# A change to a kernel

A Trainium2 kernel in Tile. Each change is traced through the code before it is run; then its result is given, and at the end why.

## The inputs

From the reference program:

~~~python
kernel_name = 'mk_gnn_preln_d4_gnn_r16_3c1c4b'
~~~

The reference program's inputs, by name, type and shape:

~~~text
x: float32 [3125, 128]
src: int32 [100000]
dst: int32 [100000]
edge_type_16: int32 [100000]
edge_weight: float32 [100000]
L0_gnn_W1: float32 [128, 128]
L0_gnn_a_src1: float32 [4, 32]
L0_gnn_a_dst1: float32 [4, 32]
L0_gnn_b1: float32 [128]
L0_gnn_W2: float32 [128, 128]
L0_gnn_a_src2: float32 [4, 32]
L0_gnn_a_dst2: float32 [4, 32]
L0_gnn_b2: float32 [128]
L1_gnn_weights: float32 [4, 128, 128]
L2_gnn_Wself1: float32 [128, 128]
L2_gnn_Wneigh1: float32 [128, 128]
L2_gnn_b1: float32 [128]
L2_gnn_Wself2: float32 [128, 128]
L2_gnn_Wneigh2: float32 [128, 128]
L2_gnn_b2: float32 [128]
L2_gnn_Wself3: float32 [128, 128]
L2_gnn_Wneigh3: float32 [128, 128]
L2_gnn_b3: float32 [128]
L2_gnn_Wskip1: float32 [128, 128]
L2_gnn_Wskip2: float32 [128, 128]
L2_gnn_g1: float32 [128]
L2_gnn_beta1: float32 [128]
L2_gnn_g2: float32 [128]
L2_gnn_beta2: float32 [128]
L2_gnn_g3: float32 [128]
L2_gnn_beta3: float32 [128]
L2_gnn_a1: float32 []
L2_gnn_a2: float32 []
L2_gnn_a3: float32 []
L3_gnn_edge_emb_W: float32 [16, 32]
L3_gnn_msg_W: float32 [128, 160]
L3_gnn_msg_b: float32 [128]
L3_gnn_upd_W: float32 [128, 128]
L3_gnn_upd_b: float32 [128]
L3_gnn_ln_g: float32 [128]
L3_gnn_ln_b: float32 [128]
~~~

## The kernel

This version passes the check below. Parts that the changes do not touch are left out, as marked.

~~~python
from contextlib import ExitStack
import concourse.bass as bass
import concourse.tile as tile
from concourse import mybir
from concourse._compat import with_exitstack
F32 = mybir.dt.float32
BF16 = mybir.dt.bfloat16
I32 = mybir.dt.int32
U8 = mybir.dt.uint8
FP8 = mybir.dt.float8e4
AF = mybir.ActivationFunctionType
OP = mybir.AluOpType
AX = mybir.AxisListType
PSUM = bass.MemoryType.PSUM
DRAM = bass.MemoryType.DRAM
P = 128
N = 3125
NB = 25
NP = NB * P
TAIL = N - (NB - 1) * P
D = 128
E = 100000
ROWS = -(-E // P)
EP = ROWS * P
NT = 16
ET = 32
HEADS = 4
HC = D // HEADS
KL = 4
NBK = NB * NB
SLOTS = -(-(ROWS + NBK - 1) // 8) * 8
SLOTS3 = -(-(ROWS + NB - 1) // 8) * 8
CH = [(c * 512, min(512, NP - c * 512)) for c in range(-(-NP // 512))]
MOST = 16.0
SPREAD = 60.0
GB = 5
GN = NB // GB
GW = GB * P
F1 = HC + 1
F2 = 2 * F1
CAP = [8, 4, 3, 3] + 15 * [2] + 6 * [1]
N_SLOTS = [NB * c + NB * c % 2 for c in CAP]
BASE = [sum(N_SLOTS[:d]) * P for d in range(NB + 1)]
TABLE = BASE[NB] + 9 * NB * P
EC = 896
# ... lines 46 to 51 stand in the diff
CB = [(q, min(4, NB - q)) for q in range(0, NB, 4)]
def bc(ap, shape):
    return ap.to_broadcast(shape)
def row_bcast(ap, width):
    return bass.AP(tensor=ap.tensor, offset=ap.offset, ap=[[0, P], [1, width]])
class Gnn:
    def __init__(self, ctx, tc, a, out):
        self.tc, self.nc, self.a, self.out = tc, tc.nc, a, out
        self.const = ctx.enter_context(tc.tile_pool(name="const", bufs=1))
        self.fence = {}
        self.dram = ctx.enter_context(tc.tile_pool(name="dram", bufs=1, space=DRAM))
    def constants(self):
        nc, k = self.nc, self.const
        jp = k.tile([P, P], I32, name="jp")
        nc.gpsimd.iota(jp, pattern=[[1, P]], base=0, channel_multiplier=-1)
        self.ident = k.tile([P, P], F32, name="ident")
        nc.vector.tensor_scalar(self.ident, jp, 0.0, None, op0=OP.is_equal)
        self.ident16 = k.tile([P, P], BF16, name="ident16")
        nc.vector.tensor_copy(self.ident16, self.ident)
        self.after = k.tile([P, P], F32, name="after")
        nc.vector.tensor_scalar(self.after, jp, 0.0, None, op0=OP.is_gt)
        self.ones = k.tile([P, P], F32, name="ones")
        nc.vector.memset(self.ones, 1.0)
        self.lane = k.tile([P, P], F32, name="lane")
        nc.gpsimd.iota(self.lane, pattern=[[1, P]], base=0, channel_multiplier=0,
                       allow_small_or_imprecise_dtypes=True)
        self.part = k.tile([P, 1], F32, name="part")
        nc.gpsimd.iota(self.part, pattern=[[1, 1]], base=0, channel_multiplier=1,
                       allow_small_or_imprecise_dtypes=True)
        self.real = k.tile([P, 1], F32, name="real")
        nc.vector.tensor_scalar(self.real, self.part, float(TAIL), None, op0=OP.is_lt)
# ... lines 83 to 90 left out
    def to_block(self, pool, out, value):
        nc = self.nc
        whole = pool.tile(list(value.shape), I32, name="whole")
        nc.vector.tensor_copy(whole, value)
        nc.vector.tensor_scalar(whole, whole, 7, None, op0=OP.arith_shift_right)
        nc.vector.tensor_copy(out, whole)
    def scatter_sorted(self, work, psum, rec, key, nb, dst):
# ... lines 98 to 103 left out
        pre = psum.tile([P, 2, nb], F32, name="pre")
        nc.tensor.matmul(pre[:, 0, :], lhsT=self.after, rhs=tot, start=True, stop=True)
        nc.tensor.matmul(pre[:, 1, :], lhsT=self.ones, rhs=tot, start=True, stop=True)
        both = work.tile([P, 2, nb], F32, name="both")
        nc.vector.tensor_copy(both, pre)
        upto = work.tile([P, nb], F32, name="upto")
# ... lines 110 to 125 left out
    def wait_for(self, ins, other):
        self.tc.add_manual_dep(ins, other.name,
                               mybir.DependencyInfo(mybir.DependencyClass.Sync, mybir.DependencyReason.DATA),
                               reason="rows are in place")
    def read(self, dma, table):
        self.wait_for(dma.ins, self.fence[table.tensor.name])
    def scatter(self, dst, parts, **bounds):
# ... lines 133 to 135 left out
        for idx, rows in parts:
# ... lines 137 to 142 left out
        fence = nc.sync.dma_start(seen, dst[0:1, 0:4])
        for ins in done:
            self.wait_for(fence.ins, ins)
        self.fence[key] = fence.ins
    def sort_edges(self):
        nc, tc, a = self.nc, self.tc, self.a
        self.sorted = self.dram.tile([EP, 4], F32, name="sorted")
        halfway = self.dram.tile([EP, 4], F32, name="halfway")
        counts = self.dram.tile([NB, NB], F32, name="counts")
        with ExitStack() as s:
            work = s.enter_context(tc.tile_pool(name="sort", bufs=1))
            hot = s.enter_context(tc.tile_pool(name="hot", bufs=2))
# ... lines 155 to 188 left out
            self.count = self.slot_pool.tile([P, NBK], F32, name="count")
# ... lines 190 to 195 left out
    def slots(self, pool, work, psum, count, nb, n_slots, extra):
# ... lines 197 to 203 left out
        end = cumsum(count, "end")
# ... lines 205 to 214 left out
        s0 = work.tile([P, nb], F32, name="s0")
# ... lines 216 to 220 left out
        nc.gpsimd.iota(number, pattern=[[1, nb]], base=0, channel_multiplier=0,
                       allow_small_or_imprecise_dtypes=True)
        slot = work.tile([P, groups], F32, name="slot")
        nc.gpsimd.iota(slot, pattern=[[P, groups]], base=0, channel_multiplier=1,
                       allow_small_or_imprecise_dtypes=True)
        names = ["row", "first", "final"] + list(extra)
        got = {m: work.tile([P, groups], F32, name="of_" + m) for m in names}
# ... lines 228 to 237 left out
        row = work.tile([P, groups], I32, name="row")
        nc.vector.tensor_add(got["row"], got["row"], slot)
        nc.vector.tensor_scalar(got["row"], got["row"], float(ROWS - 1), None, op0=OP.min)
        nc.vector.tensor_copy(row, got["row"])
# ... lines 242 to 246 left out
    def spread(self, psum, out, col):
        ps = psum.tile([P, P], F32, name="spread_ps")
        self.nc.tensor.transpose(ps, bc(col, [P, P]), self.ident)
        self.nc.scalar.copy(out, ps)
    def flip(self, psum, out, block):
        ps = psum.tile([P, P], F32, name="spread_ps")
        self.nc.tensor.transpose(ps, block, self.ident)
        self.nc.scalar.copy(out, ps)
    def slot_records(self, hot, row, g):
        r = hot.tile([P, P * 4], F32, name="records")
        self.read(self.nc.gpsimd.indirect_dma_start(
            out=r, out_offset=None, in_=self.sorted.rearrange("(r e) f -> r (e f)", e=P),
            in_offset=bass.IndirectOffsetOnAxis(ap=row[:, g : g + 1], axis=0)), self.sorted)
# ... lines 260 to 271 stand in the diff
            psum = s.enter_context(tc.tile_pool(name="plan_ps", bufs=4, space=PSUM))
            db = work.tile([P, NB, NB], F32, name="db")
            nc.gpsimd.iota(db, pattern=[[P, NB], [0, NB]], base=0, channel_multiplier=0,
                           allow_small_or_imprecise_dtypes=True)
            sb = work.tile([P, NB, NB], F32, name="sb")
            nc.gpsimd.iota(sb, pattern=[[0, NB], [P, NB]], base=0, channel_multiplier=0,
                           allow_small_or_imprecise_dtypes=True)
            to = work.tile([P, NB, NB], F32, name="to")
            nc.gpsimd.iota(to, pattern=[[1, NB], [P * NB, NB]], base=0, channel_multiplier=0,
                           allow_small_or_imprecise_dtypes=True)
            flat = lambda t: t.rearrange("p a b -> p (a b)")
            row, goes_on, ends, got, _ = self.slots(
                k, work, psum, self.count, NBK, SLOTS, {"d": flat(db), "s": flat(sb), "to": flat(to)})
            nc.vector.tensor_scalar(ends, ends, -float(1 << 17), float(1 << 17), op0=OP.mult, op1=OP.add)
            nc.vector.tensor_add(got["to"], got["to"], ends)
            place = work.tile([P, 1], F32, name="place")
            nc.vector.tensor_scalar(place, self.part, float(NB), None, op0=OP.mult)
            for g in range(g1):
                at, cols = slice(g, g + 1), slice(g * P, (g + 1) * P)
                r = self.slot_records(hot, row, g)
                for f, base, table in ((0, "s", self.src_of), (1, "d", self.dst_of), (3, None, self.w_of)):
                    t = hot.tile([P, P], F32, name=f"field{f}")
                    if base:
                        nc.vector.tensor_scalar(t, r[:, :, f], got[base][:, at], None, op0=OP.subtract)
                    else:
                        nc.vector.tensor_copy(t, r[:, :, f])
                    self.flip(psum, table[:, cols], t)
                self.spread(psum, self.on_of[:, cols], goes_on[:, at])
# ... lines 300 to 321 stand in the diff
            row, goes_on, _, got, s_end = self.slots(c, work, psum, count3, NB, SLOTS3, {"d": db})
            final = work.tile([P, NB], F32, name="final3")
            nc.vector.tensor_scalar(final, s_end, -1.0, float(P), op0=OP.add, op1=OP.mult)
            nc.vector.tensor_scalar(self.last3, final, self.part, None, op0=OP.add)
            for g in range(g3):
                at, cols = slice(g, g + 1), slice(g * P, (g + 1) * P)
                r = self.slot_records(hot, row, g)
                t = hot.tile([P, P], F32, name="field_d")
                nc.vector.tensor_scalar(t, r[:, :, 1], got["d"][:, at], None, op0=OP.subtract)
                self.flip(psum, self.dst3_of[:, cols], t)
                u = hot.tile([P, P], F32, name="field_r")
                nc.vector.scalar_tensor_tensor(u, r[:, :, 0], float(NT), r[:, :, 2], op0=OP.mult, op1=OP.add)
                v = hot.tile([P, P], F32, name="from_row")
                self.flip(psum, v, u)
                nc.vector.tensor_copy(self.from3_of[:, cols], v)
                self.spread(psum, self.on3_of[:, cols], goes_on[:, at])
    def build_graph(self):
# ... lines 339 to 341 left out
        with ExitStack() as s:
            hot = s.enter_context(tc.tile_pool(name="build", bufs=3))
# ... lines 344 to 347 left out
            def parts(prev):
# ... lines 349 to 361 left out
                            ps = psum.tile([P, 2, 2 * P], F32, name="ps")
# ... lines 363 to 369 left out
    def load_graph(self, dst, b, weights=False):
        g = self.graph
        one, row = 2 * P, NB * 2 * P
        at, step = (b * one + P, P * row) if weights else (b * P * row, one)
        self.read(self.nc.sync.dma_start(dst, bass.AP(
            tensor=g.tensor, offset=g.offset + at, ap=[[row, P], [step, NB], [1, P]])), g)
    def load(self, pool, name, shape, view=None):
        t = pool.tile(shape, F32, name="w_" + name)
        v = self.a[name]
        self.nc.sync.dma_start(t, v if view is None else view(v))
        return t
    def load_row(self, pool, name, width=D):
        return self.load(pool, name, [P, width], lambda v: row_bcast(v, width))
    def normalise(self, pool, y, x, eps=1e-5):
        nc = self.nc
        mean = pool.tile([P, NB], F32, name="mean")
        nc.vector.tensor_reduce(mean, x, axis=AX.X, op=OP.add)
        nc.vector.tensor_scalar(mean, mean, 1.0 / D, None, op0=OP.mult)
        nc.vector.tensor_tensor(y, x, bc(mean[:, :, None], [P, NB, D]), op=OP.subtract)
        square = pool.tile([P, NB, D], F32, name="square")
        nc.scalar.activation(square, y, AF.Square)
        rstd = pool.tile([P, NB], F32, name="rstd")
        nc.vector.tensor_reduce(rstd, square, axis=AX.X, op=OP.add)
# ... lines 393 to 397 left out
        for row, op in ((gain, OP.mult), (shift, OP.add)):
            self.nc.vector.tensor_tensor(y, y, bc(row[:, None, :], [P, NB, D]), op=op)
    def normal_relu(self, pool, y):
        with self.tc.tile_pool(name="norm", bufs=1) as tmp:
            self.normalise(tmp, y, self.x)
            self.nc.vector.tensor_scalar(y, y, 0.0, None, op0=OP.max)
    def copy(self, i, out, in_):
        if i % 2:
            self.nc.vector.tensor_copy(out, in_)
        else:
            self.nc.scalar.copy(out, in_)
    def to_features(self, psum, out, y):
        for i, (q, n) in enumerate(CB):
            ps = psum.tile([P, 4, P], F32, name="ps4")
# ... lines 412 to 414 left out
    def to_nodes(self, psum, y, x, use=None):
        for i, (q, n) in enumerate(CB):
            ps = psum.tile([P, 4, P], F32, name="ps4")
# ... lines 418 to 425 left out
            ps = psum.tile([P, 4, P], F32, name="ps4")
# ... lines 427 to 433 left out
            ps = psum.tile([P, 4, P], F32, name="ps4")
# ... lines 435 to 437 left out
    def gather_sum(self, stream, psum, y, weights=False):
        nc = self.nc
        ps = psum.tile([P, len(CH), 512], F32, name="ps_sum")
# ... lines 441 to 448 left out
    def survey_graph(self):
# ... lines 450 to 452 left out
        self.inv_col = self.const.tile([P, NB], F32, name="inv_col")
        with ExitStack() as s:
            one = s.enter_context(tc.tile_pool(name="survey", bufs=1))
            stream = s.enter_context(tc.tile_pool(name="survey_g", bufs=3))
# ... lines 457 to 636 left out
    def layer2(self):
        nc, tc = self.nc, self.tc
        with ExitStack() as s:
# ... lines 640 to 649 left out
            def sage(out, yT, i):
# ... lines 651 to 659 left out
                with tc.tile_pool(name="l2_norm", bufs=1) as tmp:
# ... lines 661 to 684 left out
    def layer3(self):
# ... lines 686 to 689 left out
        with ExitStack() as s:
            one = s.enter_context(tc.tile_pool(name="l3", bufs=1))
            h = one.tile([P, NB, D], F32, name="l3_h")
            hT = one.tile([P, NP], F32, name="l3_hT")
            updT = one.tile([D, D], F32, name="updT")
            upd_b, gain, shift = (self.load_row(one, f"L3_gnn_{m}") for m in ("upd_b", "ln_g", "ln_b"))
            with ExitStack() as s2:
                tmp = s2.enter_context(tc.tile_pool(name="l3_w", bufs=1))
                rows = s2.enter_context(tc.tile_pool(name="l3_rows", bufs=3))
                psum = s2.enter_context(tc.tile_pool(name="l3_ps", bufs=4, space=PSUM))
# ... lines 700 to 705 left out
                msgT = tmp.tile([D, D], F32, name="msgT")
                typeT = tmp.tile([ET, D], F32, name="typeT")
                embT = tmp.tile([ET, NT, P], F32, name="embT")
                for out, w, n, m in ((msgT, msg[:, :D], D, D), (updT, upd, D, D), (typeT, msg[:, D:], ET, D),
                                     (embT, emb, ET, NT)):
                    ps = psum.tile([P, 4, P], F32, name="ps4")
# ... lines 712 to 716 left out
                    ps = psum.tile([P, 4, P], F32, name="ps4")
# ... lines 718 to 727 left out
            with ExitStack() as s2:
                hot = s2.enter_context(tc.tile_pool(name="l3_hot", bufs=3))
                acc_pool = s2.enter_context(tc.tile_pool(name="l3_acc", bufs=3))
                psum = s2.enter_context(tc.tile_pool(name="l3_ps2", bufs=6, space=PSUM))
                prev = acc_pool.tile([P, D], F32, name="acc3_0", bufs=1)
                nc.vector.memset(prev, 0.0)
                for k0 in range(0, SLOTS3, per):
                    oh = hot.tile([P, per, P], F32, name="oh3")
# ... lines 736 to 739 left out
                    for j in range(per):
                        k = k0 + j
                        nc.gpsimd.indirect_dma_start(
                            out=m[:, j, :], out_offset=None, in_=table.rearrange("b p t f -> (b p t) f"),
                            in_offset=bass.IndirectOffsetOnAxis(ap=self.from3_of[:, k : k + 1], axis=0))
# ... lines 745 to 751 left out
            with ExitStack() as s2:
                tmp = s2.enter_context(tc.tile_pool(name="l3_end", bufs=1))
                psum = s2.enter_context(tc.tile_pool(name="l3_ps3", bufs=4, space=PSUM))
                agg = tmp.tile([P, NB, D], F32, name="agg")
                for b in range(NB):
                    nc.gpsimd.indirect_dma_start(
                        out=agg[:, b, :], out_offset=None, in_=sums.rearrange("k p f -> (k p) f"),
                        in_offset=bass.IndirectOffsetOnAxis(ap=self.last3[:, b : b + 1], axis=0))
                nc.vector.tensor_tensor(agg, agg, bc(self.inv_col[:, :, None], [P, NB, D]), op=OP.mult)
                aggT = tmp.tile([P, NP], F32, name="l3_aggT")
# ... lines 762 to 772 left out
                nc.sync.dma_start(o[(NB - 1) * P :, :], self.x[:TAIL, NB - 1, :])
class FastGnn(Gnn):
    def constants(self):
        super().constants()
        self.bad = self.const.tile([P, 3 * HEADS], F32, name="bad")
        self.nc.vector.memset(self.bad, 0.0)
    def split3(self, out, of, rest, engine=None):
        nc = self.nc
        engine = engine or nc.gpsimd
        hi, mid, lo = out
        nc.scalar.copy(hi, of)
# ... lines 784 to 796 stand in the diff
            work = s.enter_context(tc.tile_pool(name="place", bufs=1))
            hot = s.enter_context(tc.tile_pool(name="place_hot", bufs=3))
            psum = s.enter_context(tc.tile_pool(name="place_ps", bufs=1, space=PSUM))
            psum2 = s.enter_context(tc.tile_pool(name="place_ps2", bufs=2, space=PSUM))
            tile = lambda name, dt=F32: work.tile([A, EC], dt, name=name)
            rec = placed.tile([P, EK, A, FIELDS], BF16, name="rec")
            whole = E // EC
            rest = E - whole * EC
            raw = {}
            loads = (("dst", I32, NP, 0, nc.sync), ("src", I32, 0, 0, nc.scalar), ("edge_weight", F32, 0.0, 0, nc.sync),
                     ("edge_type_16", I32, 0, 0, nc.scalar), ("dst_next", I32, NP, 1, nc.sync))
# ... lines 808 to 829 left out
            db, sb, pair, unit = tile("db"), tile("sb"), tile("pair"), tile("unit")
# ... lines 831 to 844 left out
            row = psum.tile([P, P], F32, name="ps_small")
            nc.tensor.transpose(row[:, :A], bc(db[:, :1], [A, P]), self.ident[:A, :A])
            before = work.tile([A, A], F32, name="before")
# ... lines 848 to 853 left out
            cap, base, step = tile("cap"), tile("base"), tile("step")
# ... lines 855 to 866 left out
            left, wrong = tile("left"), work.tile([A, 2], F32, name="wrong")
            d0, d1 = tile("d0"), tile("d1")
# ... lines 869 to 889 left out
            lane, level = tile("lane_f"), tile("level_f")
# ... lines 891 to 902 left out
            for q, n in ((0, 4), (4, EK - 4)):
                ps = psum2.tile([P, 4, A], F32, name="ps_idx")
                for j in range(n):
                    nc.tensor.transpose(ps[:, j, :], lane[:, (q + j) * P : (q + j + 1) * P], self.ident[:A, :A])
                V.tensor_copy(idx[:, q : q + n], ps[:, :n])
            w = raw["edge_weight"]
            parts = [tile(f"w16_{i}", BF16) for i in range(3)]
            self.split3(parts, w, tile("rest"), V)
            of_i = tile("of_i", I32)
            fields = [(WT + i, p) for i, p in enumerate(parts)]
            for f, name in ((SL, "src"), (DL, "dst")):
                t = tile(f"field{f}", BF16)
# ... lines 915 to 923 stand in the diff
                    nc.tensor.transpose(ps[:, j, :], t[:, j * P : (j + 1) * P], self.ident16[:A, :A])
                nc.scalar.copy(rec[:, :, :, f], ps)
            key = self.table.tensor.name
            self.placed = []
            for c in range(ROWS):
                p, k = divmod(c, EK)
                st = nc.gpsimd.indirect_dma_start(
                    out=self.table, out_offset=bass.IndirectOffsetOnAxis(ap=idx[:, k, p : p + 1], axis=0),
                    in_=rec[:, k, p, :], in_offset=None)
                tc.declare_no_dep(st.ins, group=key, reason="each row has a place of its own")
                tc.add_to_no_dep_group(key, st.ins)
                self.placed.append(st.ins)
            sums = work.tile([A, NB], F32, name="sums")
            for d in range(NB):
                V.tensor_scalar(left, db, d + 0.5, None, op0=OP.is_lt, op1=OP.add, accum_out=sums[:, d : d + 1])
            ps = psum.tile([P, P], F32, name="ps_small")
# ... lines 940 to 964 stand in the diff
            hot = s.enter_context(tc.tile_pool(name="build_hot", bufs=2))
            out = s.enter_context(tc.tile_pool(name="build_out", bufs=2))
            psum = s.enter_context(tc.tile_pool(name="build_ps", bufs=3, space=PSUM))
            ps_keys = s.enter_context(tc.tile_pool(name="build_keys", bufs=2, space=PSUM))
            lane = one.tile([P, P, 2], BF16, name="lane16")
            nc.vector.tensor_copy(lane, bc(self.lane[:, :, None], [P, P, 2]))
            minus = one.tile([P, 1], F32, name="minus_most")
            nc.vector.memset(minus, -MOST)
            above = one.tile([P, NB * len(CB)], F32, name="above")
            for db in range(NB):
                cap = CAP[db]
                n_slots = N_SLOTS[db]
                halves = -(-n_slots // P)
                rows = n_slots // halves
                r = slots.tile([P, 2, P, FIELDS], BF16, name="slots")
                ld = nc.sync.dma_start(r[:rows, :halves], self.table[BASE[db] : BASE[db + 1]].rearrange(
                    "(a s e) f -> s a e f", a=halves, e=P))
                need = self.placed[: ENDS[db]]
                for ins in need:
                    self.wait_for(ld.ins, ins)
                tc.declare_no_dep(ld.ins, group=self.table.tensor.name, keep=need, reason="its edges are in these")
                w_out = out.tile([P, NB, P], F32, name="w_out")
                keys = ps_keys.tile([P, WT + 3, N_SLOTS[0]], BF16, name="keys")
                for a in range(halves):
# ... lines 989 to 994 stand in the diff
                    wide = [P, h, P, 2]
                    key = lambda f: bc(keys[:, f, x0 : x0 + 2 * h].rearrange("p (a b) -> p a b", b=2)[:, :, None, :], wide)
                    oh_s, oh_d = (hot.tile([P, BATCH // 2, P, 2], BF16, name=m) for m in ("oh_s", "oh_d"))
                    oh_w = hot.tile([P, 3, BATCH // 2, P, 2], BF16, name="oh_w")
                    for oh, f in ((oh_s, SL), (oh_d, DL)):
                        nc.vector.tensor_tensor(oh[:, :h], bc(lane[:, None], wide), key(f), op=OP.is_equal)
                    for t in range(3):
                        nc.vector.tensor_tensor(oh_w[:, t, :h], oh_s[:, :h], key(WT + t), op=OP.mult)
                    for x in range(k):
                        sb, c = divmod(x0 + x, cap)
# ... lines 1005 to 1010 left out
                        of = (slice(None), x // 2, slice(None), x % 2)
# ... lines 1012 to 1024 left out
    def load_graph(self, dst, b, weights=False):
        self.nc.sync.dma_start(dst.rearrange("p b s -> p (b s)"), self.weights[b])
    def attention(self, y, suffix):
        nc, tc = self.nc, self.tc
        with ExitStack() as s:
# ... lines 1030 to 1032 left out
            parts = one.tile([P, NB, HEADS, 3, F2], BF16, name="parts")
            bias = self.load_row(one, f"L0_gnn_b{suffix}")
            with ExitStack() as s2:
                tmp = s2.enter_context(tc.tile_pool(name="gat_h", bufs=1))
# ... lines 1037 to 1091 left out
            with ExitStack() as s2:
                tmp = s2.enter_context(tc.tile_pool(name="gat_r", bufs=1))
# ... lines 1094 to 1102 left out
                    rest = tmp.tile([P, GB, HEADS, F2], F32, name="rest")
                    self.split3([parts[:, at, :, i] for i in range(3)], r, rest)
            with ExitStack() as s2:
                stream = s2.enter_context(tc.tile_pool(name="gat_c", bufs=8))
# ... lines 1107 to 1127 left out
                        row = rows.tile([P, GW], F32, name="row")
# ... lines 1129 to 1163 left out
        with tc.tile_pool(name="l0", bufs=1) as one:
# ... lines 1165 to 1171 left out
    def layer1(self):
        nc, tc = self.nc, self.tc
        with ExitStack() as s:
# ... lines 1175 to 1191 left out
            with tc.tile_pool(name="l1_ps", bufs=4, space=PSUM) as psum, tc.tile_pool(name="l1_first", bufs=1) as tmp:
# ... lines 1193 to 1196 left out
            stream = s.enter_context(tc.tile_pool(name="l1_g", bufs=3))
# ... lines 1198 to 1221 left out
    def layer2(self):
        nc, tc = self.nc, self.tc
        last = 3 * D
        with ExitStack() as s:
# ... lines 1226 to 1244 left out
            def prepare(g, i):
# ... lines 1246 to 1248 left out
                    ps = psum.tile([P, 4, P], F32, name="ps_t")
# ... lines 1250 to 1268 left out
                rest = tmp.tile([P, GB, D], F32, name="rest")
                self.split3([parts[:, at, k * D : (k + 1) * D] for k in range(3)], z, rest)
            def finish(g, i):
                at = slice(g * GB, (g + 1) * GB)
                t = own[:, at]
                wide = lambda row: bc(row[:, None, :], [P, GB, D])
                each = lambda v: bc(v[:, :, None], [P, GB, D])
                mean = tmp.tile([P, GB], F32, name="mean")
                nc.vector.tensor_reduce(mean, t, axis=AX.X, op=OP.add)
                nc.vector.tensor_scalar(mean, mean, 1.0 / D, None, op0=OP.mult)
                nc.vector.tensor_tensor(t, t, each(mean), op=OP.subtract)
                square = tmp.tile([P, GB, D], F32, name="square")
                nc.scalar.activation(square, t, AF.Square)
                rstd = tmp.tile([P, GB], F32, name="rstd")
                nc.vector.tensor_reduce(rstd, square, axis=AX.X, op=OP.add)
                nc.vector.tensor_scalar(rstd, rstd, 1.0 / D, 1e-5, op0=OP.mult, op1=OP.add)
                nc.scalar.activation(rstd, rstd, AF.Sqrt)
                nc.vector.reciprocal(rstd, rstd)
                nc.vector.tensor_tensor(t, t, each(rstd), op=OP.mult)
                nc.vector.tensor_tensor(t, t, wide(rows["g", i]), op=OP.mult)
                nc.vector.tensor_tensor(t, t, wide(rows["beta", i]), op=OP.add)
                below = tmp.tile([P, GB, D], F32, name="square")
                nc.vector.tensor_scalar(below, t, 0.0, rows["a", i], op0=OP.min, op1=OP.mult)
                nc.vector.scalar_tensor_tensor(t, t, 0.0, below, op0=OP.max, op1=OP.add)
                if i < 2:
                    nc.vector.tensor_add(y[:, at], t, skip[i][:, at])
                    if i == 0:
                        nc.gpsimd.tensor_tensor(skip[1][:, at], skip[1][:, at], t, op=OP.add)
                else:
                    nc.vector.tensor_add(self.x[:, at], self.x[:, at], t)
            self.normal_relu(one, y)
            tmp = s.enter_context(tc.tile_pool(name="l2_tmp", bufs=2))
            for g in range(GN):
                prepare(g, 0)
            for i in range(3):
                n = last + (i == 0)
                ready = []
                for g in range(GN):
                    for db in range(g * GB, (g + 1) * GB):
                        ps = ps_sum.tile([P, 512], F32, name="ps_agg")
                        for sb in range(NB):
                            nc.tensor.matmul(ps[:, :n], lhsT=self.counts[:, sb, db * P : (db + 1) * P], rhs=parts[:, sb, :n],
                                             start=(sb == 0), stop=(sb == NB - 1))
                        inv = self.inv_col[:, db : db + 1]
                        if i == 0:
                            nc.vector.tensor_scalar(inv, ps[:, last : last + 1], 1.0, None, op0=OP.max)
                            nc.vector.reciprocal(inv, inv)
                        t = tmp.tile([P, D], F32, name="agg_t")
                        nc.vector.tensor_reduce(t, ps[:, :last].rearrange("p (s f) -> p f s", s=3), axis=AX.X, op=OP.add)
                        nc.vector.scalar_tensor_tensor(own[:, db, :], t, inv, own[:, db, :], op0=OP.mult, op1=OP.add)
                    finish(g, i)
                if i < 2:
# ... lines 1321 to 1326 stand in the diff
        nc.vector.tensor_reduce(got, self.bad, axis=AX.X, op=OP.add)
        whole = pool.tile([1, 1], I32, name="whole")
        with tc.tile_pool(name="general_ps", bufs=1, space=PSUM) as psum:
            ps = psum.tile([P, 1], F32, name="ps_got")
            nc.tensor.matmul(ps, lhsT=self.ones, rhs=got, start=True, stop=True)
            one = pool.tile([1, 1], F32, name="one")
            nc.vector.tensor_scalar(one, ps[:1], 0.5, None, op0=OP.is_gt)
            nc.vector.tensor_copy(whole, one)
        return nc.values_load(whole, min_val=0, max_val=1)
@with_exitstack
def kernel_body(ctx, tc, a, out):
    flag = ctx.enter_context(tc.tile_pool(name="flag", bufs=1))
    with ExitStack() as s:
        g = FastGnn(s, tc, a, out)
        g.constants()
        with ExitStack() as keep:
            with tc.tile_pool(name="placed", bufs=1) as placed:
# ... lines 1344 to 1350 stand in the diff
        g.layer3()
        general = g.is_general(flag)
    with tc.If(general > 0):
        with ExitStack() as s:
            g = Gnn(s, tc, a, out)
            g.constants()
            with tc.tile_pool(name="slots", bufs=1) as g.slot_pool:
                g.sort_edges()
# ... lines 1359 to 1395 left out
~~~

## The check

Each version is built for the chip and then run in the instruction-level simulator with its race detector on. The run must end, and the outputs must be finite and agree with the reference within bounds. A version can fail by a data race, a semaphore race, a deadlock, NaN or inf, wrong values, a read of memory that it has not written, or a refusal by the build. The simulator fills memory that was never written with NaN and refuses most reads of bytes that still belong to an earlier tile. Tile gives a tile its slot at its first write; tiles of one tag take their slots in the order in which the code first writes them, while other ready work may be reordered; a deadlock over slots is found when the kernel is built.

## Change 1, to the kernel above

~~~diff
--- before.py
+++ after.py
@@ -46,6 +46,8 @@
 EPART = -(-E // EC)
 EK = EC // P
 ENDS = [min(ROWS, int((E * min(1.0, (d + 1) * P / N) ** 0.5 + 720) / P) + 1) for d in range(NB)]
+LOW = [0] + [max(0, int((E * (d * P / N) ** 0.5 - 720) / P)) for d in range(1, NB)]
+WIDE = 4
 FIELDS = 8
 BATCH = 16
 SL, DL, WT, TYPE = 0, 1, 2, 5
@@ -260,12 +262,17 @@
         return r.rearrange("p (e f) -> p e f", f=4)
     def plan_slots(self):
         nc, tc, k = self.nc, self.tc, self.slot_pool
-        g1 = -(-SLOTS // P)
+        g1, g3 = -(-SLOTS // P), -(-SLOTS3 // P)
         self.src_of = k.tile([P, g1 * P], F32, name="src_of")
         self.dst_of = k.tile([P, g1 * P], F32, name="dst_of")
         self.w_of = k.tile([P, g1 * P], F32, name="w_of")
         self.on_of = k.tile([P, g1 * P], F32, name="on_of")
         self.to_of = k.tile([P, g1 * P], I32, name="to_of")
+        c = self.const
+        self.dst3_of = c.tile([P, g3 * P], F32, name="dst3_of")
+        self.on3_of = c.tile([P, g3 * P], F32, name="on3_of")
+        self.from3_of = c.tile([P, g3 * P], I32, name="from3_of")
+        self.last3 = c.tile([P, NB], I32, name="last3")
         with ExitStack() as s:
             work = s.enter_context(tc.tile_pool(name="plan", bufs=1))
             hot = s.enter_context(tc.tile_pool(name="plan2", bufs=2))
@@ -300,22 +307,12 @@
                 t = hot.tile([P, P], F32, name="to_row")
                 self.spread(psum, t, got["to"][:, at])
                 nc.vector.tensor_scalar(self.to_of[:, cols], t, place, None, op0=OP.add)
-        self.plan_rows()
-    def counts_of_blocks(self, pool):
-        t = pool.tile([P, NB], F32, name="count3")
-        self.nc.vector.tensor_reduce(t, self.count.rearrange("p (a b) -> p a b", b=NB), axis=AX.X, op=OP.add)
-        return t
-    def plan_rows(self):
-        nc, tc, c, g3 = self.nc, self.tc, self.const, -(-SLOTS3 // P)
-        self.dst3_of = c.tile([P, g3 * P], F32, name="dst3_of")
-        self.on3_of = c.tile([P, g3 * P], F32, name="on3_of")
-        self.from3_of = c.tile([P, g3 * P], I32, name="from3_of")
-        self.last3 = c.tile([P, NB], I32, name="last3")
         with ExitStack() as s:
             work = s.enter_context(tc.tile_pool(name="plan3", bufs=1))
             hot = s.enter_context(tc.tile_pool(name="plan4", bufs=2))
             psum = s.enter_context(tc.tile_pool(name="plan3_ps", bufs=4, space=PSUM))
-            count3 = self.counts_of_blocks(work)
+            count3 = work.tile([P, NB], F32, name="count3")
+            nc.vector.tensor_reduce(count3, self.count.rearrange("p (a b) -> p a b", b=NB), axis=AX.X, op=OP.add)
             db = work.tile([P, NB], F32, name="db3")
             nc.gpsimd.iota(db, pattern=[[P, NB]], base=0, channel_multiplier=0,
                            allow_small_or_imprecise_dtypes=True)
@@ -784,13 +781,12 @@
         engine.tensor_tensor(rest, of, hi, op=OP.subtract)
         nc.scalar.copy(mid, rest)
         engine.tensor_tensor(lo, rest, mid, op=OP.subtract)
-    def counts_of_blocks(self, pool):
-        return self.count3
     def place_edges(self, placed):
         nc, tc, a = self.nc, self.tc, self.a
         self.table = self.dram.tile([TABLE, FIELDS], BF16, name="table")
-        self.sorted = self.dram.tile([EP, 4], F32, name="sorted")
-        self.count3 = self.const.tile([P, NB], F32, name="count3")
+        self.types = self.dram.tile([1, EPART * EC], BF16, name="types")
+        self.src_of = self.const.tile([P, EPART, EK], I32, name="src_of")
+        self.dst_of = self.const.tile([P, EPART, EK], F32, name="dst_of")
         n_pair = (NB + 1) // 2
         A = EPART
         with ExitStack() as s:
@@ -915,9 +911,9 @@
                 whole_of(of_i, raw[name], OP.bitwise_and, 127)
                 nc.scalar.copy(t, of_i)
                 fields.append((f, t))
-            t = tile("field_type", BF16)
-            nc.scalar.copy(t, raw["edge_type_16"])
-            fields.append((TYPE, t))
+            t_type = tile("field_type", BF16)
+            nc.scalar.copy(t_type, raw["edge_type_16"])
+            fields.append((TYPE, t_type))
             for f, t in fields:
                 ps = psum2.tile([P, EK, A], BF16, name="ps_rec")
                 for j in range(EK):
@@ -940,25 +936,29 @@
             nc.tensor.matmul(ps[:, :NB], lhsT=self.ones[:A], rhs=sums, start=True, stop=True)
             upto = work.tile([P, NB], F32, name="upto")
             V.tensor_copy(upto, ps[:, :NB])
-            V.tensor_copy(self.count3[:, :1], upto[:, :1])
-            V.tensor_sub(self.count3[:, 1:], upto[:, 1:], upto[:, : NB - 1])
+            beyond = work.tile([P, 2, NB], F32, name="beyond")
+            V.memset(beyond, 0.0)
             for d in range(NB):
-                V.tensor_scalar(upto[:, d : d + 1], upto[:, d : d + 1], float(ENDS[d] * P), None, op0=OP.is_gt)
-            V.tensor_reduce(self.bad[:, :1], upto, axis=AX.X, op=OP.add)
-            rows = work.tile([A, EC, 4], F32, name="rows")
-            nc.scalar.copy(rows[:, :, 0], raw["src"])
-            nc.scalar.copy(rows[:, :, 1], raw["dst"])
-            nc.scalar.copy(rows[:, :, 2], raw["edge_type_16"])
-            nc.scalar.copy(rows[:, :, 3], w)
-            full = EP // EC
-            nc.sync.dma_start(self.sorted[: full * EC].rearrange("(p c) f -> p c f", c=EC), rows[:full])
-            end = nc.sync.dma_start(self.sorted[full * EC :][None], rows[full : full + 1, : EP - full * EC])
-            self.fence[self.sorted.tensor.name] = end.ins
+                V.tensor_scalar(beyond[:, 0, d : d + 1], upto[:, d : d + 1], float(ENDS[d] * P), None, op0=OP.is_gt)
+                if d >= WIDE:
+                    V.tensor_scalar(beyond[:, 1, d : d + 1], upto[:, d - 1 : d], float(LOW[d] * P), None, op0=OP.is_lt)
+            V.tensor_reduce(self.bad[:, :1], beyond.rearrange("p i d -> p (i d)"), axis=AX.X, op=OP.add)
+            nc.sync.dma_start(self.types.rearrange("o (p c) -> (o p) c", c=EC), t_type)
+            s0 = tile("s0")
+            nc.scalar.copy(s0, raw["src"])
+            for out, of in ((self.src_of, s0), (self.dst_of, d0)):
+                for q, n in ((0, 4), (4, EK - 4)):
+                    ps = psum2.tile([P, 4, A], F32, name="ps_idx")
+                    for j in range(n):
+                        nc.tensor.transpose(ps[:, j, :], of[:, (q + j) * P : (q + j + 1) * P], self.ident[:A, :A])
+                    nc.scalar.copy(out.rearrange("p a k -> p k a")[:, q : q + n], ps[:, :n])
     def build_blocks(self, counts):
         nc, tc = self.nc, self.tc
         self.inv_col = self.const.tile([P, NB], F32, name="inv_col")
         self.counts = counts.tile([P, NB, NP], FP8, name="counts8")
         self.weights = self.dram.tile([NB, P, NP], F32, name="weights")
+        self.wide = self.dram.tile([2, sum(N_SLOTS[:WIDE]) * P], BF16, name="wide")
+        self.wide_dl = self.const.tile([P, sum(N_SLOTS[:WIDE])], BF16, name="wide_dl")
         with ExitStack() as s:
             one = s.enter_context(tc.tile_pool(name="build", bufs=1))
             slots = s.enter_context(tc.tile_pool(name="build_s", bufs=2))
@@ -989,6 +989,14 @@
                     for f in range(WT + 3):
                         nc.tensor.transpose(keys[:, f, a * rows : (a + 1) * rows], r[:rows, a, :, f],
                                             self.ident16[:rows, :rows])
+                if db < WIDE:
+                    at = sum(N_SLOTS[:db])
+                    rowed = slots.tile([P, 2, 2, P], BF16, name="rowed")
+                    for i, f in enumerate((SL, TYPE)):
+                        nc.scalar.copy(rowed[:rows, i, :halves], r[:rows, :halves, :, f])
+                        nc.scalar.dma_start(self.wide[i, at * P : (at + n_slots) * P].rearrange(
+                            "(a s e) -> s a e", a=halves, e=P), rowed[:rows, i, :halves])
+                    nc.scalar.copy(self.wide_dl[:, at : at + n_slots], keys[:, DL, :n_slots])
                 for x0 in range(0, n_slots, BATCH):
                     k = min(BATCH, n_slots - x0)
                     h = k // 2
@@ -1321,6 +1329,202 @@
                     for g in range(GN):
                         prepare(g, i + 1)
             self.clear_tail()
+    def layer3(self):
+        nc, tc = self.nc, self.tc
+        V = nc.vector
+        pre = self.dram.tile([NP, D], F32, name="pre")
+        PIECE = 16
+        with ExitStack() as s:
+            one = s.enter_context(tc.tile_pool(name="l3", bufs=1))
+            h = one.tile([P, NB, D], F32, name="l3_h")
+            pre3 = one.tile([P, NB, 3, D], BF16, name="pre3")
+            type3 = one.tile([3 * ET, D], BF16, name="type3")
+            updT = one.tile([D, D], F32, name="updT")
+            upd_b, gain, shift = (self.load_row(one, f"L3_gnn_{m}") for m in ("upd_b", "ln_g", "ln_b"))
+            of32_i = one.tile([3 * ET, 1], I32, name="of32_i")
+            of32 = one.tile([3 * ET, 1], F32, name="of32")
+            nc.gpsimd.iota(of32_i, pattern=[[0, 1]], base=0, channel_multiplier=1)
+            V.tensor_scalar(of32_i, of32_i, ET - 1, None, op0=OP.bitwise_and)
+            V.tensor_copy(of32, of32_i)
+            fin = s.enter_context(tc.tile_pool(name="l3_fin", bufs=2))
+            def normal(y, x, n):
+                each = lambda v: bc(v[:, :n, None], [P, n, D])
+                mean = fin.tile([P, GB], F32, name="mean")
+                V.tensor_reduce(mean[:, :n], x, axis=AX.X, op=OP.add)
+                V.tensor_scalar(mean[:, :n], mean[:, :n], 1.0 / D, None, op0=OP.mult)
+                V.tensor_tensor(y, x, each(mean), op=OP.subtract)
+                square = fin.tile([P, GB, D], F32, name="square")[:, :n]
+                nc.scalar.activation(square, y, AF.Square)
+                rstd = fin.tile([P, GB], F32, name="rstd")
+                V.tensor_reduce(rstd[:, :n], square, axis=AX.X, op=OP.add)
+                V.tensor_scalar(rstd[:, :n], rstd[:, :n], 1.0 / D, 1e-5, op0=OP.mult, op1=OP.add)
+                nc.scalar.activation(rstd[:, :n], rstd[:, :n], AF.Sqrt)
+                V.reciprocal(rstd[:, :n], rstd[:, :n])
+                V.tensor_tensor(y, y, each(rstd), op=OP.mult)
+            with ExitStack() as s2:
+                tmp = s2.enter_context(tc.tile_pool(name="l3_w", bufs=1))
+                two = s2.enter_context(tc.tile_pool(name="l3_two", bufs=2))
+                psum = s2.enter_context(tc.tile_pool(name="l3_ps", bufs=4, space=PSUM))
+                msg = self.load(tmp, "L3_gnn_msg_W", [D, D + ET])
+                upd = self.load(tmp, "L3_gnn_upd_W", [D, D])
+                emb = self.load(tmp, "L3_gnn_edge_emb_W", [NT, ET])
+                msg_b = self.load_row(tmp, "L3_gnn_msg_b")
+                msgT = tmp.tile([D, D], F32, name="msgT")
+                typeT = tmp.tile([ET, D], F32, name="typeT")
+                embT = tmp.tile([ET, 3, ET], F32, name="embT")
+                V.memset(embT, 0.0)
+                for out, w, n, m in ((msgT, msg[:, :D], D, D), (updT, upd, D, D), (typeT, msg[:, D:], ET, D),
+                                     (embT, emb, ET, NT)):
+                    ps = psum.tile([P, 4, P], F32, name="ps4")
+                    nc.tensor.transpose(ps[:n, 0, :m], w, self.ident[:m, :m])
+                    got = ps[:n, 0, :m]
+                    if out is embT:
+                        V.tensor_copy(embT[:, :, :NT], bc(got[:, None, :], [ET, 3, NT]))
+                    else:
+                        V.tensor_copy(out, got)
+                ps = psum.tile([P, 4, P], F32, name="ps4")
+                nc.tensor.matmul(ps[: 3 * ET, 0, :], lhsT=embT.rearrange("p i t -> p (i t)"), rhs=typeT, start=True, stop=True)
+                whole, rest = (tmp.tile([3 * ET, D], F32, name=m) for m in ("whole_t", "rest_t"))
+                V.tensor_tensor(whole, ps[: 3 * ET, 0, :], msg_b[: 3 * ET], op=OP.add)
+                parts = [tmp.tile([3 * ET, D], BF16, name=f"type_part{i}") for i in range(3)]
+                self.split3(parts, whole, rest, V)
+                for i, part in enumerate(parts):
+                    V.tensor_copy(type3[i * ET : (i + 1) * ET], part[i * ET : (i + 1) * ET])
+                for g in range(GN):
+                    at = slice(g * GB, (g + 1) * GB)
+                    normal(h[:, at], self.x[:, at], GB)
+                    V.tensor_scalar(h[:, at], h[:, at], 0.0, None, op0=OP.max)
+                    hT = two.tile([P, GB, P], F32, name="l3_hT")
+                    own = two.tile([P, GB, D], F32, name="own")
+                    for q, n in ((0, 4), (4, 1)):
+                        ps = psum.tile([P, 4, P], F32, name="ps4")
+                        for j in range(n):
+                            nc.tensor.transpose(ps[:, j, :], h[:, g * GB + q + j, :], self.ident)
+                        nc.scalar.copy(hT[:, q : q + n], ps[:, :n])
+                        ps = psum.tile([P, 4, P], F32, name="ps4")
+                        for j in range(n):
+                            nc.tensor.matmul(ps[:, j, :], lhsT=hT[:, q + j, :], rhs=msgT, start=True, stop=True)
+                        nc.scalar.copy(own[:, q : q + n], ps[:, :n])
+                    nc.sync.dma_start(pre[g * GB * P : (g + 1) * GB * P].rearrange("(b p) f -> p b f", p=P), own)
+                    rest = two.tile([P, GB, D], F32, name="rest")
+                    self.split3([pre3[:, at, i] for i in range(3)], own, rest, V)
+                    V.tensor_tensor(h[:, at], h[:, at], bc(upd_b[:, None, :], [P, GB, D]), op=OP.add)
+            got = s.enter_context(tc.tile_pool(name="l3_got", bufs=6))
+            hot = s.enter_context(tc.tile_pool(name="l3_hot", bufs=3))
+            line = s.enter_context(tc.tile_pool(name="l3_line", bufs=2))
+            psum = s.enter_context(tc.tile_pool(name="l3_ps2", bufs=2, space=PSUM))
+            ps_one = s.enter_context(tc.tile_pool(name="l3_ps1", bufs=1, space=PSUM))
+            keys = ps_one.tile([P, 512], F32, name="keys")
+            def finish(d, ps):
+                agg = fin.tile([P, D], F32, name="agg")
+                nc.scalar.activation(agg, ps, AF.Copy, scale=self.inv_col[:, d : d + 1])
+                ps = psum.tile([P, 4, P], F32, name="ps_m")
+                nc.tensor.transpose(ps[:, 0, :], agg, self.ident)
+                aggT = fin.tile([P, P], F32, name="aggT")
+                nc.scalar.copy(aggT, ps[:, 0, :])
+                nc.tensor.matmul(ps[:, 1, :], lhsT=aggT, rhs=updT, start=True, stop=True)
+                V.tensor_tensor(h[:, d], h[:, d], ps[:, 1, :], op=OP.add)
+            def leave(a, b):
+                t = h[:, a:b]
+                normal(t, t, b - a)
+                for row, op in ((gain, OP.mult), (shift, OP.add)):
+                    V.tensor_tensor(t, t, bc(row[:, None, :], [P, b - a, D]), op=op)
+                x = self.x[:, a:b]
+                V.tensor_add(x, x, t)
+                whole = min(b, NB - 1)
+                if whole > a:
+                    nc.sync.dma_start(self.out[a * P : whole * P].rearrange("(b p) f -> p b f", p=P), self.x[:, a:whole])
+                if b == NB:
+                    nc.sync.dma_start(self.out[(NB - 1) * P :, :], self.x[:TAIL, NB - 1, :])
+            def type_hot(row, n):
+                t = line.tile([3 * ET, PIECE, P], BF16, name="type_row")
+                nc.sync.dma_start(t[:, :n], bc(row, [3 * ET, n * P]).rearrange("p (a e) -> p a e", e=P))
+                out = line.tile([3 * ET, PIECE, P], BF16, name="type_hot")
+                V.tensor_scalar(out[:, :n], t[:, :n], of32, None, op0=OP.is_equal)
+                return out
+            def products():
+                for d in range(WIDE):
+                    at = sum(N_SLOTS[:d])
+                    n_slots = CAP[d] * NB
+                    of = keys[:, 200 * (d % 2) :][:, :n_slots]
+                    nc.scalar.copy(of, self.wide_dl[:, at : at + n_slots])
+                    agg = ps_one.tile([P, D], F32, name="agg_wide")
+                    for x0 in range(0, n_slots, PIECE):
+                        n = min(PIECE, n_slots - x0)
+                        a = (at + x0) * P
+                        row = line.tile([P, PIECE, P], BF16, name="src_row")
+                        nc.sync.dma_start(row[:, :n], bc(self.wide[0:1, a : a + n * P], [P, n * P]).rearrange(
+                            "p (a e) -> p a e", e=P))
+                        src_hot = line.tile([P, PIECE, P], BF16, name="src_hot")
+                        V.tensor_scalar(src_hot[:, :n], row[:, :n], self.part, None, op0=OP.is_equal)
+                        typ = type_hot(self.wide[1:2, a : a + n * P], n)
+                        for y0 in range(0, n, 4):
+                            k = min(4, n - y0)
+                            oh = hot.tile([P, 4, P], F32, name="oh_wide")
+                            V.tensor_tensor(oh[:, :k], bc(self.lane[:, None, :], [P, k, P]),
+                                            bc(of[:, x0 + y0 : x0 + y0 + k, None], [P, k, P]), op=OP.is_equal)
+                            ps = psum.tile([P, 4, P], F32, name="ps_m")
+                            for j in range(k):
+                                for i in range(3):
+                                    nc.tensor.matmul(ps[:, j, :], lhsT=src_hot[:, y0 + j, :],
+                                                     rhs=pre3[:, (x0 + y0 + j) // CAP[d], i], start=(i == 0), stop=False)
+                                nc.tensor.matmul(ps[:, j, :], lhsT=typ[:, y0 + j, :], rhs=type3, start=False, stop=True)
+                            m = hot.tile([P, 4, D], F32, name="m_wide")
+                            nc.scalar.activation(m[:, :k], ps[:, :k], AF.Relu)
+                            for j in range(k):
+                                x = x0 + y0 + j
+                                nc.tensor.matmul(agg, lhsT=oh[:, j, :], rhs=m[:, j, :], start=(x == 0), stop=(x == n_slots - 1))
+                            yield
+                    finish(d, agg)
+                leave(0, WIDE)
+            def fetches():
+                agg, of = {}, {}
+                flat = lambda t: t.rearrange("p a k -> p (a k)")
+                left = list(range(WIDE, NB))
+                gone = WIDE
+                for c0 in range(LOW[WIDE], ROWS, PIECE):
+                    n = min(PIECE, ROWS - c0)
+                    typ = type_hot(self.types[:, c0 * P : (c0 + n) * P], n)
+                    for y0 in range(0, n, 4):
+                        k = min(4, n - y0)
+                        a = c0 + y0
+                        m = got.tile([P, 4, D], F32, name="m_far")
+                        for j in range(k):
+                            nc.gpsimd.indirect_dma_start(
+                                out=m[:, j, :], out_offset=None, in_=pre,
+                                in_offset=bass.IndirectOffsetOnAxis(ap=flat(self.src_of)[:, a + j : a + j + 1], axis=0))
+                        ps = psum.tile([P, 4, P], F32, name="ps_t")
+                        for j in range(k):
+                            nc.tensor.matmul(ps[:, j, :], lhsT=typ[:, y0 + j, :], rhs=type3, start=True, stop=True)
+                        V.tensor_tensor(m[:, :k], ps[:, :k], m[:, :k], op=OP.add)
+                        nc.scalar.activation(m[:, :k], m[:, :k], AF.Relu)
+                        for d in list(left):
+                            lo, hi = max(a, LOW[d]), min(a + k, ENDS[d])
+                            if lo >= hi:
+                                continue
+                            if d not in agg:
+                                agg[d] = psum.tile([P, D], F32, name="agg_far")
+                                of[d] = keys[:, 320 + 96 * (d % 2) :][:, : ENDS[d] - LOW[d]]
+                                V.tensor_scalar(of[d], flat(self.dst_of)[:, LOW[d] : ENDS[d]], float(-d * P), None, op0=OP.add)
+                            oh = hot.tile([P, 4, P], F32, name="oh_far")
+                            r = hi - lo
+                            V.tensor_tensor(oh[:, :r], bc(self.lane[:, None, :], [P, r, P]),
+                                            bc(of[d][:, lo - LOW[d] : hi - LOW[d], None], [P, r, P]), op=OP.is_equal)
+                            for c in range(lo, hi):
+                                nc.tensor.matmul(agg[d], lhsT=oh[:, c - lo, :], rhs=m[:, c - a, :],
+                                                 start=(c == LOW[d]), stop=(c == ENDS[d] - 1))
+                            if hi == ENDS[d]:
+                                finish(d, agg.pop(d))
+                                left.remove(d)
+                                if d + 1 - gone == GB or d >= NB - 2:
+                                    leave(gone, d + 1)
+                                    gone = d + 1
+                        yield
+            both = [products(), fetches()]
+            while both:
+                for steps in list(both):
+                    if next(steps, both) is both:
+                        both.remove(steps)
     def is_general(self, pool):
         nc, tc = self.nc, self.tc
         got = pool.tile([P, 1], F32, name="got")
@@ -1344,7 +1548,6 @@
                 g.place_edges(placed)
                 counts = keep.enter_context(tc.tile_pool(name="counts", bufs=1, side="right"))
                 g.build_blocks(counts)
-            g.plan_rows()
             g.layer0()
             g.layer1()
             g.layer2()
~~~

### Trace

1. Diff hunks, in order.
   - Constants: `LOW` and `WIDE = 4` are new.
   - `plan_slots`: `plan_rows` is folded in, and `counts_of_blocks` goes.
   - `place_edges`: `sorted` and `count3` go. DRAM `types` and const `src_of`, `dst_of` arrive, `t` becomes `t_type`, and `beyond` and `s0` are new. Tag `ps_idx` is used again.
   - `build_blocks`: DRAM `wide`, const `wide_dl` and tag `rowed` are new.
   - `FastGnn.layer3` is new. Its PSUM tags are `ps_m`, `ps_t`, `agg_far`, `keys` and `agg_wide`; its SBUF pools are `l3_fin`, `l3_got`, `l3_hot` and `l3_line`.
   - `kernel_body` drops `g.plan_rows()`.

2. Removed names. `self.sorted` is read in `slot_records`, which only the general `Gnn` reaches after `g.sort_edges()` creates it. `dst3_of`, `on3_of`, `from3_of` and `last3` are read by `Gnn.layer3`, and `plan_slots` still writes them. The fast path overrides `layer3`. No reader is left without a writer.

3. Edge order. EC=896, EK=7 and EPART=112, so edge = 896a + 128k + lane. `of[:, (q + j) * P : ...]` is [112,128], its transpose is [128,112], and it lands at `p k a`. Flat column 7a+k therefore holds edges 128(7a+k) onward. Passes of 4 and 3 fill all 784 columns, and the reads end at column 781. `ps_idx` is 4·112·4 = 1792 B, inside a bank. `types` holds 100352 elements, and the reads end at 100096. Sources are padded with 0, so gathers stay in bounds. Destinations are padded with 3200; for d=24 this gives 128, which matches no lane.
   Does `d0` still hold the destinations? The lines that write it are left out, so this stays open.

4. Guard. Columns before `LOW[d]` must hold only blocks below d, which means `upto[d-1] >= LOW[d]*P`; the `is_lt` test flags the opposite. `upto` is no longer overwritten, since results go to `beyond`, zeroed by `V.memset(beyond, 0.0)`. The reduction covers 50 written values. Sound.

5. `wide`. For db=0, n_slots=200, halves=2 and rows=100; slot = 100a+s both in `keys` and in `"(a s e) -> s a e"`. Sizes are 200, 100, 76 and 76, sum 452, with offsets 0, 200, 300 and 376. All bytes are written and fewer are read. `keys[:, DL, :n_slots]` is a bf16 read of PSUM by ScalarE, which the Trainium skill's PSUM page permits for reads of any dtype. Lanes up to 127 are exact in bf16.
   What do unfilled slots hold? The table fill is left out. The count build needs `oh_s` or `oh_d` to miss on them, because counts carry no weight. A fill equal across fields would miss in type as well, giving a zero message. The printed lines cannot settle a mixed fill.

6. Banks of layer 3. `psum` has three tags with two buffers, 6 banks; `ps_one` has `keys` and `agg_wide`, 2 banks. The sum is 8 of 8, and `l3_ps` has closed with `s2` before. It fits exactly.

7. Can more than two `agg_far` be open? 781.25·sqrt(128/3125) is about 158.11. `LOW[4]`=310, `ENDS[4]`=360, `LOW[6]`=381. At the end, `ENDS[22]` = int(758.3+5.6)+1 = 764 and `LOW[24]` = int(774.6−5.6) = 768. Block d is finished before d+2 starts. Even within one group of four, `list(left)` visits the older first. Two slots suffice.

8. Start and stop. Columns run 310 to 781 in sixteens; 472 = 29·16+8. Each d covers max(a,LOW) to min(a+k,ENDS), so `start` fires once at LOW and `stop` once at ENDS−1. `ENDS[23]`=781 and `ENDS[24]`=782 are both reached in the last group, 778–781. `leave` runs (0,4), (4,9), (9,14), (14,19), (19,24) and (24,25). The last has whole=24, not above a, so only the TAIL store goes out. Every output row is stored once.

9. `keys` columns. Wide blocks use 0–199, 200–299, 0–74 and 200–274. Far blocks use 320 or 416 with width at most 50. They are disjoint, and d+2 overwrites d only after its reads. ScalarE writes while VectorE works in the same bank: is this a collision? It is one tile, and Tile serializes same-bank pairs of engines within a tensor. Closed.

10. Accumulation bits. In `ps_m` each j finishes its three pre3 matmuls and the type matmul before j+1 clears the bank's bits; data stays. `agg_wide` and each `agg_far` have banks of their own, so an interleaved `start=True` elsewhere does not touch them. In `finish`, the transpose half is complete before the second matmul writes columns 128–255.

11. Shared tags between generators. `type_hot` has two buffers; products and fetches each keep one over up to four yields. When products leaves the short piece of d=0 (8 slots, two yields), it takes a new tile while fetches still holds one. Its own old one has had its last read in code order, so a slot of the free pool returns. Live tiles never exceed two, and no cycle forms. `m_far`, `oh_wide`, `oh_far` and `m_wide` die within their own step. `ps_m` in `finish` is taken when earlier `ps_m` tiles have had their last read in code order.

12. Algebra. Wide: `src_hot` [src,e] against `pre3[:, x // CAP]` gives [e,f], matching slot = sb·cap+c. `type3` has rows 0–31 hi, 32–63 mid and 64–95 lo; `of32` = p & 31 matches one row of each. `msg_b` sits in `whole`. Then Relu, and `oh` [e,n] against m sums by destination. Far: gathered `pre` plus the type term, the same Relu. The mean scale comes from `inv_col`, written in layer 2. `upd_b` is added to h only after hT is copied from it. The old tail between agg and the norm is left out, so an extra operation there cannot be checked.

13. Order through DRAM. `pre`, `types` and `wide` are Tile DRAM tiles written by plain DMAs and read under their own handles, as `weights` is. Completion waits come from Tile; no `declare_no_dep` covers them. The gather names `in_=pre` in full, so it depends on all five stores.

14. Operands. Each matmul pairs bf16 with bf16 or F32 with F32. `V.tensor_tensor(m, ps, m)` and the `keys` compare each take one PSUM input. `embT` is zeroed before its first 16 columns are filled. Copies to `type3` start at partitions 0, 32 and 64, the same on both sides. `activation(..., AF.Copy, scale=[P,1])` is a pointer scale, legal.

15. Space. h 12.8 KB, pre3 19.2, line 32, hot 18, got 12 and fin about 8 give near 105 KB; the 80 KB of counts close with `keep` earlier. Const loses 10.7 KB and gains 7.2. `rows` (14.3 KB) gives way to `s0` (3.6 KB).

16. Weighing. No certain fault was found. The riskiest access is the gather from `pre` together with two open `agg_far` tiles, closed by whole-tensor tracking and `agg.pop(d)` before d+2. The residue is unseen: the fill of empty table slots, the content of `d0`, and the form of `self.out`. The forecast is a pass; wrong values would be the likeliest failure.

Verdict before the run: it passes the check (chance of passing: 74 in 100).

### Result

The version passed the check. It also gave the right result on a Trainium2 chip.

## Why change 1 passed

A near version read memory that it had not written, or went out of bounds:

~~~text
RuntimeError: Attempt to read data for sbuf tensor mean_31067 (id: 2887) accessed memory that's potentially conflicting with
  - mean_28531 (line 1352, id: 2595)
~~~

From that version to this one:

~~~diff
--- before.py
+++ after.py
@@ -1352,5 +1352,5 @@
                 mean = fin.tile([P, GB], F32, name="mean")
                 V.tensor_reduce(mean[:, :n], x, axis=AX.X, op=OP.add)
-                V.tensor_scalar(mean, mean, 1.0 / D, None, op0=OP.mult)
+                V.tensor_scalar(mean[:, :n], mean[:, :n], 1.0 / D, None, op0=OP.mult)
                 V.tensor_tensor(y, x, each(mean), op=OP.subtract)
                 square = fin.tile([P, GB, D], F32, name="square")[:, :n]
~~~

`normal(y, x, n)` was the easiest place to break. It allocates `mean` and `rstd` as `[P, GB]`, so 5 columns, but `leave(0, WIDE)` calls it with n=4 and the last `leave` with n=1. `V.tensor_reduce(mean[:, :n], x, ...)` writes only n columns. The line that keeps this right is `V.tensor_scalar(mean[:, :n], mean[:, :n], 1.0 / D, ...)`, which reads exactly what was written. `rstd[:, :n]`, `square` with its `[:, :n]` and `each`, with `v[:, :n, None]`, follow the same bound.

The near version scaled the whole `mean`. Its message names `mean_31067` reading bytes that still conflict with `mean_28531`, an earlier tile of the same tag in `fin` (`bufs=2`). The call must be a `leave` with n below 5, because the calls with n=GB write all five columns. The rule, refusal of a read of bytes that still belong to an earlier tile, comes from the check's statement and the message. The stray columns (one for n=4, four for n=1) are never used, since `each` cuts them off, so chip harm from the near version is doubtful and not run.

Elsewhere, 6+2 PSUM banks fit in 8, and `agg_far` needs only two slots: `ENDS[22]`=764 lies below `LOW[24]`=768.

The trace in hindsight. The inventory of `layer3` in step 1 is short: it leaves out the PSUM tag `ps4` and the SBUF pools `l3`, `l3_w` and `l3_two`. The pass rested on steps 6 to 8 and 10, whose bank counts, windows and start/stop columns recount correctly. Step 8 even listed `leave` over (0,4) and (24,25), the short calls, but no step followed them into `normal`, so the written width of `mean` was not checked; step 16 named the gather from `pre` as the riskiest access instead. The result settles, for the tested inputs, the doubts on `d0`, the fill of empty table slots, the form of `self.out` and the old tail of the layer. Steps 3, 5, 12 and 16 left those open because the lines are left out. It also agrees with the guesses on tracking in steps 11 and 13.

To carry over. When a helper allocates scratch tiles at full width and is called with a smaller n, check that every instruction reading a tile, in-place scaling included, is cut to the columns written in that same call, and run it for the shortest call.
